# A change to a kernel

A Trainium2 kernel in raw Bass. Each change is traced through the code before it is run; then its result is given, and at the end why.

## The inputs

From the reference program:

~~~python
kernel_name = 'mk_conv_preact_d1_conv_nchw64_r2_bae7de'
_drawn_inputs = setup_inputs
def setup_inputs(seed: int=0):
    np.random.seed(seed)
    _w = jnp.asarray
    def _rec_inputs():
        import jax
        import jax.numpy as jnp
        _gk = jax.random.key(seed)
        x = -9.26e-05 + 0.9999 * jax.random.normal(jax.random.fold_in(_gk, 1), (16, 32, 96, 96), jnp.float32)
        return x
    x = _rec_inputs()
    def _L0_conv_setup():
        import jax, jax.numpy as jnp
        import numpy as np
        NUM_FEAT = 32
        N_EXPERTS = 7
        RES_SCALE = 1.0
        def _conv2d_same(x_nchw, w_oihw, b):
            y = jax.lax.conv_general_dilated(x_nchw, w_oihw, window_strides=(1, 1), padding='SAME', dimension_numbers=('NCHW', 'OIHW', 'NCHW'))
            return y + b[None, :, None, None]
        key = jax.random.key(seed)
        ks = jax.random.split(key, 12)
        B, C, H, W = (16, NUM_FEAT, 96, 96)
        s = 0.05
        inp = {'x': jax.random.normal(ks[0], (B, C, H, W), jnp.float32), 'conv1_w': jax.random.normal(ks[1], (C, C, 3, 3), jnp.float32) * s, 'conv1_b': jax.random.normal(ks[2], (C,), jnp.float32) * s, 'conv2_w': jax.random.normal(ks[3], (C, C, 3, 3), jnp.float32) * s, 'conv2_b': jax.random.normal(ks[4], (C,), jnp.float32) * s, 'experts_w1': jax.random.normal(ks[5], (N_EXPERTS, C, C, 3, 3), jnp.float32) * s, 'experts_b1': jax.random.normal(ks[6], (N_EXPERTS, C), jnp.float32) * s, 'experts_w2': jax.random.normal(ks[7], (N_EXPERTS, C, C, 3, 3), jnp.float32) * s, 'experts_b2': jax.random.normal(ks[8], (N_EXPERTS, C), jnp.float32) * s, 'gate_w': jax.random.normal(ks[9], (N_EXPERTS, C), jnp.float32) * (1.0 / np.sqrt(C)), 'gate_b': jax.random.normal(ks[10], (N_EXPERTS,), jnp.float32) * 0.01}
        return inp
    _L0_conv_all = _L0_conv_setup()
    _L0_conv_in = {k: v for k, v in _L0_conv_all.items() if k in ('conv1_w', 'conv1_b', 'conv2_w', 'conv2_b', 'experts_w1', 'experts_b1', 'experts_w2', 'experts_b2', 'gate_w', 'gate_b')}
    del _L0_conv_all
    return {'x': x, 'L0_conv_conv1_w': _L0_conv_in['conv1_w'], 'L0_conv_conv1_b': _L0_conv_in['conv1_b'], 'L0_conv_conv2_w': _L0_conv_in['conv2_w'], 'L0_conv_conv2_b': _L0_conv_in['conv2_b'], 'L0_conv_experts_w1': _L0_conv_in['experts_w1'], 'L0_conv_experts_b1': _L0_conv_in['experts_b1'], 'L0_conv_experts_w2': _L0_conv_in['experts_w2'], 'L0_conv_experts_b2': _L0_conv_in['experts_b2'], 'L0_conv_gate_w': _L0_conv_in['gate_w'], 'L0_conv_gate_b': _L0_conv_in['gate_b']}
def setup_inputs(seed=0):
    import zlib
    import numpy as np
    out = dict(_drawn_inputs(seed))
    spreads = {}
    factors = {'L0_conv_conv1_b': 3.598,
     'L0_conv_experts_b1': 8.0,
     'L0_conv_experts_b2': 5.905,
     'L0_conv_gate_w': 64.0,
     'L0_conv_gate_b': 36.976}
    for name, (base, spread) in spreads.items():
        noise = np.random.default_rng([zlib.crc32(name.encode()), seed]).standard_normal(out[name].shape)
        drawn = base * np.exp(spread * noise) if base else spread * noise
        out[name] = jnp.asarray(drawn.astype(out[name].dtype))
    for name, factor in factors.items():
        out[name] = (out[name] * factor).astype(out[name].dtype)
    return out
~~~

## The kernel

This version passes the check below. Parts that the changes do not touch are left out, as marked.

~~~python
from contextlib import ExitStack
import concourse.bass as bass
from concourse import mybir
F32 = mybir.dt.float32
F16 = mybir.dt.float16
ALU = mybir.AluOpType
ACT = mybir.ActivationFunctionType
AX_X = mybir.AxisListType.X
P = 128
EPS = 1e-5
WS = 16.0
HS = 0.25
STRAIGHT, CROSSED = 0, 1
HI, LO = 0, 1
PRODUCTS = ((HI, HI), (HI, LO), (LO, HI))
WSETS = 3
# ... lines 17 to 23 stand in the diff
        self.i, self.c = i, c
    def plus(self, n):
        return Sample(self.i, self.c + n)
    @property
    def number(self):
        return self.i * RING + self.c
    @property
    def parity(self):
        return self.c % 2
    @property
    def ring(self):
        return self.c % RING
    @property
    def lap(self):
        return self.i + self.c // RING
    def known(self, value):
        return isinstance(self.i, int) and self.number == value
    def at_least(self, value):
        if not isinstance(self.i, int):
            assert self.c >= value or self.c + (LAPS - 1) * RING < value
        return self.c >= value
def build(nc, x, w1, b1, w2, b2, ew1, eb1, ew2, eb2, gw, gb, out):
    N, C, H, W = x.shape
    E = ew1.shape[0]
    G = P // C
    NB = H // G
    NS = NB + 1
    RP = W + 2
    GRP = 5
    SPG = NS // GRP
    PIX = NB * W
    TAPS = 3 * 2 * C
    E1 = E + 1
    assert G == 4 and NS == GRP * SPG and SPG * W <= 512 and E1 == 8
    STAT = 6
    SC = PIX // STAT
    LOAD = 16 * G
    STORE = 2 * LOAD
    ctx = ExitStack()
    with ctx:
        def sb(name, shape, dt=F32):
            return ctx.enter_context(nc.sbuf_tensor(name, shape, dt))
        def sem(name):
            return ctx.enter_context(nc.semaphore(name))
        img = [sb(f"img{i}", [P, NB, W]) for i in range(RING)]
        xh = [sb(f"xh{i}", [P, NB, W]) for i in range(2)]
        a1 = [sb(f"a1_{i}", [P, 2, NB, RP], F16) for i in range(2)]
        c1 = [sb(f"c1_{i}", [P, 2, NS, RP], F16) for i in range(2)]
# ... lines 72 to 76 left out
        bank = sb("bank", [P, E1, 2, TAPS + 1])
        mix = sb("mix", [P, 2, 2, TAPS + 1])
        wts = [[sb(f"wts{i}_{k}", [P, 2, 2, TAPS], F16) for k in range(2)] for i in range(WSETS)]
# ... lines 80 to 82 left out
        ident = sb("ident", [P, P])
        pick = sb("pick", [P, C])
        same = sb("same", [P, P])
# ... lines 86 to 90 left out
        stats = [sb(f"stats{i}", [P, STAT, 6]) for i in range(RING)]
        mv = [sb(f"mv{i}", [P, 2]) for i in range(RING)]
        col = [sb(f"col{i}", [P, 16]) for i in range(RING)]
# ... lines 94 to 96 left out
        gate = [sb(f"gate{i}", [P, E]) for i in range(RING)]
        NUMBER, VEPS, NMEAN, RSTD, NBIAS, RS1, RB, B1, POOLED, NMAX, ESUM, RSUM, MEAN, VAR, SCALED, B2 = range(16)
        pg = [ctx.enter_context(nc.psum_tensor(f"pg{i}", [P, 512], F32)) for i in range(GRP)]
        pstat = ctx.enter_context(nc.psum_tensor("pstat", [P, 512], F32))
        pgate = ctx.enter_context(nc.psum_tensor("pgate", [P, 512], F32))
# ... lines 102 to 108 stand in the diff
        w_in = [sem(f"w_in{v}") for v in range(2)]
        s_in = sem("s_in")
        ident_ok = sem("ident_ok")
        table_ok = sem("table_ok")
        pads_ok = sem("pads_ok")
# ... lines 114 to 117 left out
        wt_ps = sem("wt_ps")
        wt_act = sem("wt_act")
        wt_dve = sem("wt_dve")
# ... lines 121 to 123 left out
        coef_ok = sem("coef_ok")
        xh_ok = sem("xh_ok")
        hi1_ok = sem("hi1_ok")
        lo1_ok = sem("lo1_ok")
        gwp_ok = sem("gwp_ok")
        gate_ps = sem("gate_ps")
        logit_ok = sem("logit_ok")
        expo_ok = sem("expo_ok")
        bias_ok = sem("bias_ok")
        mix_step = sem("mix_step")
        mix_ok = sem("mix_ok")
        whi_ok = sem("whi_ok")
        w_ok = sem("w_ok")
        res_ok = sem("res_ok")
        conv1_ps = sem("conv1_ps")
        hid_ok = sem("hid_ok")
        lo2_ok = sem("lo2_ok")
        conv2_ps = sem("conv2_ps")
        fin_ok = sem("fin_ok")
        dve_link = sem("dve_link")
# ... lines 144 to 150 left out
                self.eng.wait_ge(self.sem, self.base + self.n)
        def halves(t):
            return t[0:P // 2], t[P // 2:P]
        def g_parity(s, g):
# ... lines 155 to 160 stand in the diff
                assert t.c >= first and t.c + (LAPS - 1) * RING < N
                step(t, *args)
            elif first <= t.number < N:
                step(t, *args)
        def schedule(slot, eng, begin, first, last, link=None, per_slot=0):
# ... lines 166 to 168 left out
            with eng.Fori(0, LAPS) as i:
                if link:
                    link.base, link.n = i * (per_slot * RING) + start, 0
                for c in range(RING):
                    slot(Sample(i, first + c))
                if link:
                    assert link.n == per_slot * RING, link.n
            if link:
# ... lines 177 to 182 stand in the diff
            xv = x.rearrange("n c (k g) w -> n g c k w", g=G)
            ov = out.rearrange("n c (k g) w -> n g c k w", g=G)
            def load(t):
                if early(t):
                    for arrived, b0 in ((x_half[t.ring], 0), (x_in[t.ring], NB // 2)):
                        for g in range(G):
                            sp.dma_start(img[t.ring][g * C:(g + 1) * C, b0:b0 + NB // 2, :],
                                         xv[t.number, g, :, b0:b0 + NB // 2, :]).then_inc(arrived, 16)
                    return
                if not isinstance(t.i, int) or t.at_least(RING):
                    sp.wait_ge(stored[t.ring], STORE * (t.lap + 1))
                for g in range(G):
                    sp.dma_start(img[t.ring][g * C:(g + 1) * C, :, :],
                                 xv[t.number, g]).then_inc(x_in[t.ring], 16)
            def store(t, half):
# ... lines 198 to 201 left out
                for g0, g1 in pieces:
                    b0, b1 = g0 * SPG, min(g1 * SPG, NB)
                    sp.wait_ge(fin_ok, t.number * GRP + g1)
                    for g in range(G):
# ... lines 206 to 228 stand in the diff
        @block.tensor
        def _(pe):
            pe.wait_ge(ident_ok, 1)
            def transpose_table():
                pe.wait_ge(small_ok, 1)
                nc.tensor.transpose(pset[:, 0:32], small[:, :, :].rearrange("p g c -> p (g c)"),
                                    ident[0:32, 0:32]).then_inc(table_ps, 1)
            def transpose_kernels(n):
# ... lines 237 to 255 stand in the diff
            def gather_rows(t):
                pe.wait_ge(mv_ok, t.number + 1)
                nc.tensor.matmul(pstat[:, 0:3 * G], same[:, :],
                                 triples[t.parity][:, :, :].rearrange("p g a -> p (g a)"),
                                 start=True, stop=True).then_inc(rows_ps, 1)
            def logits(t):
                pe.wait_ge(gwp_ok, t.number + 1)
                if not t.known(0):
                    pe.wait_ge(logit_ok, t.number)
                nc.tensor.matmul(pgate[:, 0:E], ones[:, :], gwp[t.ring][:, :],
# ... lines 266 to 273 stand in the diff
                                pg[g][side * 64:side * 64 + 64, at:at + nb * W].rearrange("p (b w) -> p b w", w=W),
                                wts[s.c % WSETS][kind][:, v, weight, kw * 64:(kw + 1) * 64],
                                tile[:, image, b0:b0 + nb, kw:kw + W],
# ... lines 277 to 279 left out
            def conv1_sides(s, g):
                lo = g * SPG
                skip = 1 if g == 0 else 0
                return ((STRAIGHT, a1[s.parity], lo - 1 + skip, SPG - skip, skip * W),
# ... lines 284 to 314 stand in the diff
                    pe.wait_ge(hid_ok, (s.number + 1) * GRP + g + 1)
                n = min(SPG, NB - g * SPG)
# ... lines 317 to 336 stand in the diff
                run(conv1_group, s, 0, 2, 1)
# ... lines 338 to 344 stand in the diff
                run(conv2_group, s, -1, 0, 2)
                run(conv2_group, s, -1, 0, 3)
                run(conv2_group, s, -1, 0, 4)
            schedule(slot, pe, 1, 2, 16)
        @block.scalar
        def _(act):
            def load_kernels():
                for v, ew, bw in ((0, ew1, w1), (1, ew2, w2)):
                    kernels = ew.rearrange("e o c h w -> (e o) (c h w)")
                    act.dma_start(natural[:, v, 0, :], kernels[0:P, :]).then_inc(w_in[v], 16)
                    act.dma_start(natural[0:(E - 4) * C, v, 1, :], kernels[P:E * C, :]).then_inc(w_in[v], 16)
                    act.dma_start(natural[(E - 4) * C:P, v, 1, :],
                                  bw.rearrange("o c h w -> o (c h w)")).then_inc(w_in[v], 16)
            def copy_kernels(n):
                v, eg, part = n // 4, n // 2 % 2, n % 2
# ... lines 360 to 393 stand in the diff
                               mix[:, E % 2, :, 0:TAPS]).then_inc(whi_ok, 1)
            def hidden(s, g):
                c = col[s.ring]
                act.wait_ge(conv1_ps, s.number * GRP + g + 1)
                if not (s.known(0) and g < 2):
                    act.wait_ge(lo2_ok, s.number * GRP + g - 1)
                if g == 0 and s.at_least(2):
                    act.wait_ge(conv2_ps, (s.number - 1) * GRP)
                elif g == 0:
                    act.wait_ge(pads_ok, 2)
                j0, j1 = g * SPG, (g + 1) * SPG
                for o in (hid[g_parity(s, g)][:, :, :], a2[s.parity][:, HI, j0:j1, 1:1 + W]):
                    last = nc.scalar.activation(
                        o, pg[g][:, 0:SPG * W].rearrange("p (b w) -> p b w", w=W), ACT.Relu,
                        bias=c[:, B1:B1 + 1], scale=HS / WS)
                last.then_inc(hid_ok, 1)
            def cross2(t, half):
                if half == 1:
                    act.wait_ge(rim_ok, 2 * t.number + 1)
                else:
                    act.wait_ge(lo2_ok, (t.number + 1) * GRP)
                    if t.at_least(2):
                        act.wait_ge(conv2_ps, (t.number - 1) * GRP)
                d, a = (halves(k[t.parity])[half].rearrange("p a b w -> p a (b w)").bitcast(F32) for k in (c2, a2))
                first = (1 - half) * RP // 2
                last = nc.scalar.copy(d, a[:, :, first:first + NB * RP // 2])
# ... lines 420 to 438 stand in the diff
                run(hidden, s, 0, 0, 2)
                run(hidden, s, 0, 0, 3)
                run(normalise, s, 2, 2)
                run(hidden, s, 0, 0, 4)
                run(weights_high, s, 1, 2)
                run(high_part, s, 2, 2)
# ... lines 445 to 467 stand in the diff
                nc.vector.tensor_scalar(triples[t.parity][:, :, 2], row[:, 1, :], mv[t.ring][:, 1:2], None,
                                        ALU.mult).then_inc(mv_ok, 1)
            def channel_moments(t):
                c = col[t.ring]
                dve.wait_ge(rows_ps, t.number + 1)
                nc.vector.tensor_copy(c[:, NUMBER:NUMBER + 1], pstat[:, 0:1])
                link(nc.vector.bn_aggr(c[:, MEAN:VAR + 1], pstat[:, 0:3 * G]))
                nc.vector.tensor_scalar(c[:, NMEAN:NMEAN + 1], c[:, MEAN:MEAN + 1], -1.0, None, ALU.mult)
                nc.vector.tensor_scalar(c[:, VEPS:VEPS + 1], c[:, VAR:VAR + 1], EPS, None,
                                        ALU.add).then_inc(veps_ok, 1)
            def softmax_in(t):
                c = col[t.ring]
                dve.wait_ge(gate_ps, t.number + 1)
                link(nc.vector.scalar_tensor_tensor(out=logit[t.ring][:, :], in0=pgate[:, 0:E],
                                                    scalar=1.0 / G, in1=gbias[:, :],
                                                    op0=ALU.mult, op1=ALU.add))
                nc.vector.tensor_reduce(c[:, NMAX:NMAX + 1], logit[t.ring][:, :], AX_X, ALU.max,
                                        negate=True).then_inc(logit_ok, 1)
            def softmax_out(t):
                c = col[t.ring]
                dve.wait_ge(expo_ok, t.number + 1)
                link(nc.vector.reciprocal(c[:, RSUM:RSUM + 1], c[:, ESUM:ESUM + 1]))
# ... lines 490 to 512 stand in the diff
                for a, b in ((0, 1), (1, 0)):
                    last = nc.vector.tensor_copy(halves(cr)[a].rearrange("p v a b -> p (v a b)"),
                                                 halves(st)[b].rearrange("p v a b -> p (v a b)"))
                last.then_inc(w_ok, 1)
            def hidden_low(s, g):
                dve.wait_ge(hid_ok, s.number * GRP + g + 1)
                j0, j1 = g * SPG, (g + 1) * SPG
                nc.vector.tensor_tensor(a2[s.parity][:, LO, j0:j1, 1:1 + W], hid[g_parity(s, g)][:, :, :],
                                        a2[s.parity][:, HI, j0:j1, 1:1 + W], ALU.subtract).then_inc(lo2_ok, 1)
            def clear_rim(s, g):
                dve.wait_ge(lo2_ok, s.number * GRP + g + 1)
                p0, j = (P - 2 * C, 0) if g == 0 else (P - C, NS - 1)
                nc.vector.memset(a2[s.parity][p0:p0 + C, :, j, 1:1 + W], 0.0).then_inc(rim_ok, 1)
            def finish(s, g):
                dve.wait_ge(conv2_ps, s.number * GRP + g + 1)
                if g == 0:
                    dve.wait_ge(res_ok, s.number + 1)
                b0, b1 = g * SPG, min((g + 1) * SPG, NB)
                r = img[s.ring][:, b0:b1, :]
                nc.vector.scalar_tensor_tensor(
                    out=r, in0=pg[g][:, 0:(b1 - b0) * W].rearrange("p (b w) -> p b w", w=W),
                    scalar=1.0 / (WS * HS), in1=r, op0=ALU.mult, op1=ALU.add).then_inc(fin_ok, 1)
            def repeat_table():
                dve.wait_ge(s_in, 16 * 6)
                link(nc.vector.tensor_copy(small[:, 1, :], small[:, 0, :]))
                nc.vector.tensor_copy(small[:, 2:4, :], small[:, 0:2, :]).then_inc(small_ok, 1)
            def pad_kernels(v):
                dve.wait_ge(w_in[v], 16 * 3)
                for eg in range(2):
                    last = nc.vector.tensor_copy(padded[:, v, eg, :, 1:4, :],
                                             natural[:, v, eg, :].rearrange("p (c h w) -> p w h c", c=C, h=3))
                last.then_inc(padded_ok[v], 1)
            def row_constants():
# ... lines 546 to 551 left out
                for i in range(2):
                    last = nc.vector.tensor_copy(triples[i][:, :, 0], row[:, 1, :])
                link(last)
            def copy_table():
                dve.wait_ge(table_ps, 1)
                link(nc.vector.tensor_copy(table[:, :], pset[:, 0:3 * E + 2]))
                nc.vector.tensor_scalar(bank[:, :, :, TAPS:].rearrange("p e v a -> p v (e a)"),
                                        table[:, E:].rearrange("p (v e) -> p v e", v=2), WS, None,
                                        ALU.mult).then_inc(table_ok, 1)
            def copy_kernels(n):
                v, eg, part = n // 4, n // 2 % 2, n % 2
# ... lines 563 to 614 stand in the diff
                run(hidden_low, s, 0, 0, 0)
                run(aggregate, s, 2, 2)
                run(clear_rim, s, 0, 0, 0)
# ... lines 618 to 640 left out
        def _(pool):
# ... lines 642 to 653 left out
            nc.gpsimd.dma_start(gbias[:, :], gb.rearrange("(a e) -> a e", a=1).to_broadcast([P, E])).then_inc(s_in, 16)
            for straight, shifted in ((a1, c1), (a2, a2)):
                for i in range(2):
                    link(nc.gpsimd.memset(straight[i][:, :, :, 0:RP:RP - 1], 0.0))
                    last = nc.gpsimd.memset(shifted[i][:, :, 0:NS:NS - 1, :], 0.0)
                last.then_inc(pads_ok, 1)
            def coefficients(t):
# ... lines 661 to 663 left out
                nc.gpsimd.tensor_tensor(c[:, NBIAS:NBIAS + 1], c[:, NMEAN:NMEAN + 1], c[:, RSTD:RSTD + 1],
                                        ALU.mult).then_inc(coef_ok, 1)
# ... lines 666 to 668 left out
                link(nc.gpsimd.tensor_tensor(c[:, POOLED:POOLED + 1], c[:, SCALED:SCALED + 1],
                                             c[:, NBIAS:NBIAS + 1], ALU.add))
                if t.known(0):
# ... lines 672 to 687 stand in the diff
                link(nc.gpsimd.tensor_tensor(c[:, RB:RB + 1], c[:, B2:B2 + 1], c[:, NBIAS:NBIAS + 1], ALU.add))
            def residual(t):
                c = col[t.ring]
                for b0, b1 in ((0, NB // 2), (NB // 2, NB)):
                    last = nc.gpsimd.tensor_scalar(img[t.ring][:, b0:b1, :], img[t.ring][:, b0:b1, :],
# ... lines 693 to 707 stand in the diff
    import numpy as _np
    import concourse.bacc as _bacc
    from concourse import mybir as _mybir
# ... lines 711 to 722 left out
~~~

## The check

Each version is built for the chip and then run in the instruction-level simulator with its race detector on. The run must end, and the outputs must be finite and agree with the reference within bounds. A version can fail by a data race, a semaphore race, a deadlock, NaN or inf, wrong values, a read of memory that it has not written, or a refusal by the build. The simulator fills memory that was never written with NaN and refuses most reads of bytes that still belong to an earlier tile.

## Change 1, to the kernel above

~~~diff
--- before.py
+++ after.py
@@ -17,7 +17,7 @@
 RING = 6
 LAPS = 2
 EARLY = 2
-WARM = 7
+WARM = 8
 PARTS = 4
 class Sample:
     def __init__(self, i, c):
@@ -102,7 +102,11 @@
         pset = ctx.enter_context(nc.psum_tensor("pset", [P, 512], F32))
         x_in = [sem(f"x_in{i}") for i in range(RING)]
         crossed1 = [sem(f"crossed1_{i}") for i in range(RING)]
-        crossed1_high = [sem(f"crossed1_high{i}") for i in range(EARLY)]
+        crossed1_high = [[sem(f"crossed1_high{i}_{h}") for h in range(2)] for i in range(EARLY)]
+        crossed1_low = [sem(f"crossed1_low{i}") for i in range(EARLY)]
+        hi_half = sem("hi_half")
+        xh_half = sem("xh_half")
+        lo_half = sem("lo_half")
         crossed2 = sem("crossed2")
         stored = [sem(f"stored{i}") for i in range(RING)]
         x_half = [sem(f"x_half{i}") for i in range(EARLY)]
@@ -155,6 +159,10 @@
             return (s.c * GRP + g) % 2
         def early(t):
             return isinstance(t.i, int) and t.number < EARLY
+        def weight_sets(t, v=1):
+            return 2 * t.number + v + 1 if early(t) else t.number + EARLY + 1
+        def half_rows(h):
+            return h * NB // 2, (h + 1) * NB // 2
         def run(step, s, offset, first, *args):
             t = s.plus(offset)
             if not isinstance(t.i, int):
@@ -177,6 +185,8 @@
                 link.base, link.n = start + per_slot * RING * LAPS, 0
             for s in range(first + RING * LAPS, last + 1):
                 slot(Sample(0, s))
+        def kernels_ps(n):
+            return pg[n] if n < 4 else (pg[4], pset[:, P:], pgate[:, P:], pstat[:, P:])[n - 4]
         block = ctx.enter_context(nc.Block())
         @block.sync
         def _(sp):
@@ -206,23 +216,41 @@
                         sp.dma_start(ov[t.number, g, :, b0:b1, :],
                                      img[t.ring][g * C:(g + 1) * C, b0:b1, :]).then_inc(stored[t.ring], 16)
             def cross1(t):
-                if early(t):
-                    parts = ((hi1_ok, HI, LO, crossed1_high[t.ring]), (lo1_ok, LO, 2, crossed1[t.ring]))
+                sp.wait_ge(lo1_ok, t.number + 1)
+                for half, d0 in ((0, 0), (1, 1)):
+                    sp.dma_start(halves(c1[t.parity])[half][:, :, d0:d0 + NB, :].rearrange("p a b w -> p a (b w)"),
+                                 halves(a1[t.parity])[half].rearrange("p a b w -> p a (b w)")
+                                 ).then_inc(crossed1[t.ring], 16)
+            def cross1_early(t, part, h):
+                b0, b1 = half_rows(h)
+                if part == HI:
+                    sp.wait_ge((hi_half, hi1_ok)[h], t.number + 1)
+                    done = crossed1_high[t.ring][h]
                 else:
-                    parts = ((lo1_ok, HI, 2, crossed1[t.ring]),)
-                for ready, p0, p1, done in parts:
-                    sp.wait_ge(ready, t.number + 1)
-                    for half, d0 in ((0, 0), (1, 1)):
-                        sp.dma_start(halves(c1[t.parity])[half][:, p0:p1, d0:d0 + NB, :].rearrange("p a b w -> p a (b w)"),
-                                     halves(a1[t.parity])[half][:, p0:p1].rearrange("p a b w -> p a (b w)")
-                                     ).then_inc(done, 16)
+                    sp.wait_ge((lo_half, lo1_ok)[h], t.number + 1)
+                    done = (crossed1_low[t.ring], crossed1[t.ring])[h]
+                for half in range(2):
+                    sp.dma_start(halves(c1[t.parity])[half][:, part, half + b0:half + b1, :].rearrange("p b w -> p (b w)"),
+                                 halves(a1[t.parity])[half][:, part, b0:b1, :].rearrange("p b w -> p (b w)")
+                                 ).then_inc(done, 16)
             load(Sample(0, 0))
+            load(Sample(0, 1))
+            cross1_early(Sample(0, 0), HI, 0)
+            cross1_early(Sample(0, 0), HI, 1)
+            load(Sample(0, 2))
+            cross1_early(Sample(0, 0), LO, 0)
+            cross1_early(Sample(0, 0), LO, 1)
+            cross1_early(Sample(0, 1), HI, 0)
+            cross1_early(Sample(0, 1), HI, 1)
+            load(Sample(0, 3))
+            cross1_early(Sample(0, 1), LO, 0)
+            cross1_early(Sample(0, 1), LO, 1)
             def slot(s):
-                run(load, s, 2, 1)
-                run(cross1, s, 0, 0)
+                run(load, s, 2, 4)
+                run(cross1, s, 0, 2)
                 run(store, s, -2, 0, 0)
                 run(store, s, -2, 0, 1)
-            schedule(slot, sp, -2, 2, 17)
+            schedule(slot, sp, 2, 2, 17)
             for b in range(RING):
                 images = len(range(b, N, RING)) + (2 if b == (N - 1) % RING else 1)
                 sp.wait_ge(stored[b], STORE * images)
@@ -237,19 +265,17 @@
                 v, eg, part = n // 4, n // 2 % 2, n % 2
                 if n % 4 == 0:
                     pe.wait_ge(padded_ok[v], 1)
-                if n >= 4:
-                    pe.wait_ge(wt_act if n % 2 == 0 else wt_dve, (n - 4) // 2 + 1)
                 for j in range(3):
                     kw, row = divmod(part * 3 + j, 2)
                     last = nc.tensor.transpose(
-                        pg[n % 4][:, j * P:(j + 1) * P],
+                        kernels_ps(n)[:, j * P:(j + 1) * P],
                         padded[:, v, eg, kw, 1 - row:5 - row, :].rearrange("p h c -> p (h c)"),
                         ident[:, :])
                 last.then_inc(wt_ps, 1)
             def warm_up():
-                pe.wait_ge(whi_ok, 1)
+                pe.wait_ge(wt_dve, 2)
                 for _ in range(WARM):
-                    nc.tensor.matmul(pset[:, P:2 * P], ident[:, :], same[:, :], start=True, stop=True)
+                    nc.tensor.matmul(pg[3][:, 0:P], ident[:, :], same[:, :], start=True, stop=True)
             def wait_low_part(s):
                 pe.wait_ge(lo1_ok, s.number + 1)
                 pe.wait_ge(crossed1[s.ring], 32 * (s.lap + 1))
@@ -266,8 +292,6 @@
                                  start=True, stop=True).then_inc(gate_ps, 1)
             def products(v, s, g, pairs, *sides):
                 for image, weight in pairs:
-                    if early(s) and v == 0 and g == 0 and image == LO:
-                        wait_low_part(s)
                     for kw in range(3):
                         for side, (kind, tile, b0, nb, at) in enumerate(sides):
                             last = nc.tensor.matmul(
@@ -284,31 +308,36 @@
                         (CROSSED, c1[s.parity], lo, SPG, 0))
             def conv1_group(s, g):
                 if g == 0:
-                    pe.wait_ge(w_ok, s.number + 1)
-                    if early(s):
-                        pe.wait_ge(crossed1_high[s.ring], 32)
+                    pe.wait_ge(w_ok, weight_sets(s))
+                    wait_low_part(s)
+                pe.wait_ge(fin_ok, (s.number - 2) * GRP + g + 1)
+                products(0, s, g, PRODUCTS, *conv1_sides(s, g)).then_inc(conv1_ps, 1)
+            def early_conv1(s, g, part):
+                if part == HI:
+                    if g == 0:
+                        pe.wait_ge(w_ok, weight_sets(s, 0))
+                        pe.wait_ge(crossed1_high[s.ring][0], 32)
+                    elif g == 2:
+                        pe.wait_ge(crossed1_high[s.ring][1], 32)
+                    if s.known(0):
+                        pe.wait_ge(wt_act, 3 if g == GRP - 1 else 2)
                     else:
+                        pe.wait_ge(hid_ok, g + 1)
+                    products(0, s, g, PRODUCTS[:2], *conv1_sides(s, g))
+                else:
+                    if g == 0:
+                        pe.wait_ge(lo_half, s.number + 1)
+                        pe.wait_ge(crossed1_low[s.ring], 32)
+                    elif g == 2:
                         wait_low_part(s)
-                if s.at_least(2):
-                    pe.wait_ge(fin_ok, (s.number - 2) * GRP + g + 1)
-                else:
-                    pe.wait_ge(hid_ok, g + 1)
-                products(0, s, g, PRODUCTS, *conv1_sides(s, g)).then_inc(conv1_ps, 1)
-            def first_conv1():
-                s = Sample(0, 0)
-                pe.wait_ge(w_ok, 1)
-                pe.wait_ge(crossed1_high[0], 32)
-                pe.wait_ge(wt_act, 4)
-                pe.wait_ge(wt_dve, 4)
-                for g in range(GRP):
-                    products(0, s, g, PRODUCTS[:2], *conv1_sides(s, g))
-                for g in range(GRP):
                     products(0, s, g, PRODUCTS[2:], *conv1_sides(s, g)).then_inc(conv1_ps, 1)
             def conv2_group(s, g):
                 if g == 0:
                     pe.wait_ge(lo2_ok, (s.number + 1) * GRP)
                     pe.wait_ge(crossed2, s.number + 1)
                     pe.wait_ge(rim_ok, 2 * (s.number + 1))
+                    if early(s):
+                        pe.wait_ge(w_ok, weight_sets(s, 1))
                 if s.at_least(N - 1):
                     pe.wait_ge(fin_ok, (s.number - 1) * GRP + g + 1)
                 else:
@@ -317,20 +346,27 @@
                 products(1, s, g, PRODUCTS,
                       (CROSSED, c2[s.parity], g * SPG, n, 0),
                       (STRAIGHT, a2[s.parity], g * SPG + 1, n, 0)).then_inc(conv2_ps, 1)
-            for n in range(8):
+            for n in range(4):
                 transpose_kernels(n)
             gather_rows(Sample(0, 0))
             transpose_table()
             logits(Sample(0, 0))
+            for n in range(4, 8):
+                transpose_kernels(n)
+            warm_up()
+            for g in range(3):
+                early_conv1(Sample(0, 0), g, HI)
             gather_rows(Sample(0, 1))
+            for g in range(3, GRP):
+                early_conv1(Sample(0, 0), g, HI)
             logits(Sample(0, 1))
-            warm_up()
-            first_conv1()
-            conv1_group(Sample(0, 1), 0)
+            for g in range(GRP):
+                early_conv1(Sample(0, 0), g, LO)
+            for g in range(GRP):
+                early_conv1(Sample(0, 1), g, HI)
             gather_rows(Sample(0, 2))
-            conv1_group(Sample(0, 1), 1)
-            conv1_group(Sample(0, 1), 2)
-            conv1_group(Sample(0, 1), 3)
+            for g in range(GRP):
+                early_conv1(Sample(0, 1), g, LO)
             logits(Sample(0, 2))
             def slot(s):
                 run(conv1_group, s, 0, 2, 0)
@@ -338,7 +374,7 @@
                 run(conv1_group, s, 0, 2, 2)
                 run(conv1_group, s, 0, 2, 3)
                 run(gather_rows, s, 2, 3)
-                run(conv1_group, s, 0, 1, 4)
+                run(conv1_group, s, 0, 2, 4)
                 run(conv2_group, s, -1, 0, 0)
                 run(conv2_group, s, -1, 0, 1)
                 run(logits, s, 2, 3)
@@ -360,34 +396,43 @@
                 act.wait_ge(wt_ps, n + 1)
                 nc.scalar.mul(bank[:, 4 * eg:4 * eg + 4, v, part * 96:part * 96 + 96]
                               .rearrange("p e (j o) -> p e j o", j=3),
-                              pg[n % 4][:, 0:3 * P].rearrange("p (j e o) -> p e j o", j=3, e=4),
+                              kernels_ps(n)[:, 0:3 * P].rearrange("p (j e o) -> p e j o", j=3, e=4),
                               WS).then_inc(wt_act, 1)
+            def normal_rows(t, b0, b1):
+                c = col[t.ring]
+                return nc.scalar.activation(xh[t.parity][:, b0:b1, :], img[t.ring][:, b0:b1, :], ACT.Identity,
+                                            bias=c[:, NBIAS:NBIAS + 1], scale=c[:, RSTD:RSTD + 1])
             def normalise(t):
-                c = col[t.ring]
                 act.wait_ge(coef_ok, t.number + 1)
-                if t.at_least(2):
-                    act.wait_ge(lo1_ok, t.number - 1)
-                nc.scalar.activation(xh[t.parity][:, :, :], img[t.ring][:, :, :], ACT.Identity,
-                                     bias=c[:, NBIAS:NBIAS + 1], scale=c[:, RSTD:RSTD + 1]).then_inc(xh_ok, 1)
+                act.wait_ge(lo1_ok, t.number - 1)
+                normal_rows(t, 0, NB).then_inc(xh_ok, 1)
+            def normalise_early(t, h):
+                normal_rows(t, *half_rows(h)).then_inc((xh_half, xh_ok)[h], 1)
             def high_rows(t, b0, b1):
                 c = col[t.ring]
                 return nc.scalar.activation(a1[t.parity][:, HI, b0:b1, 1:1 + W], img[t.ring][:, b0:b1, :],
                                             ACT.Identity, bias=c[:, NBIAS:NBIAS + 1], scale=c[:, RSTD:RSTD + 1])
             def high_part(t):
                 act.wait_ge(coef_ok, t.number + 1)
-                if t.at_least(2):
-                    act.wait_ge(conv1_ps, (t.number - 1) * GRP)
-                else:
+                act.wait_ge(conv1_ps, (t.number - 1) * GRP)
+                high_rows(t, 0, NB).then_inc(hi1_ok, 1)
+            def high_early(t, h):
+                if h == 0:
+                    act.wait_ge(coef_ok, t.number + 1)
                     act.wait_ge(pads_ok, 1)
-                high_rows(t, 0, NB).then_inc(hi1_ok, 1)
+                high_rows(t, *half_rows(h)).then_inc((hi_half, hi1_ok)[h], 1)
             def exponentials(t):
                 act.wait_ge(logit_ok, t.number + 1)
                 c = col[t.ring]
                 nc.scalar.activation(expo[t.ring][:, :], logit[t.ring][:, :], ACT.Exp,
                                      bias=c[:, NMAX:NMAX + 1],
                                      accum_out=c[:, ESUM:ESUM + 1]).then_inc(expo_ok, 1)
+            def weights_high_early(t, v):
+                act.wait_ge(mix_ok, weight_sets(t, v))
+                nc.scalar.copy(wts[t.c % WSETS][STRAIGHT][:, v, HI, :],
+                               mix[:, E % 2, v, 0:TAPS]).then_inc(whi_ok, 1)
             def weights_high(t):
-                act.wait_ge(mix_ok, t.number + 1)
+                act.wait_ge(mix_ok, weight_sets(t))
                 if t.at_least(WSETS):
                     act.wait_ge(conv2_ps, (t.number - WSETS + 1) * GRP)
                 nc.scalar.copy(wts[t.c % WSETS][STRAIGHT][:, :, HI, :],
@@ -420,19 +465,34 @@
                 if half == 1:
                     last.then_inc(crossed2, 1)
             load_kernels()
-            for n in range(0, 8, 2):
-                copy_kernels(n)
-            act.wait_ge(coef_ok, 1)
-            act.wait_ge(pads_ok, 1)
-            high_rows(Sample(0, 0), 0, NB // 2)
+            copy_kernels(0)
+            copy_kernels(2)
+            high_early(Sample(0, 0), 0)
             exponentials(Sample(0, 0))
-            high_rows(Sample(0, 0), NB // 2, NB).then_inc(hi1_ok, 1)
-            normalise(Sample(0, 0))
-            weights_high(Sample(0, 0))
+            high_early(Sample(0, 0), 1)
+            normalise_early(Sample(0, 0), 0)
+            weights_high_early(Sample(0, 0), 0)
+            normalise_early(Sample(0, 0), 1)
+            copy_kernels(4)
+            copy_kernels(6)
+            high_early(Sample(0, 1), 0)
+            high_early(Sample(0, 1), 1)
             exponentials(Sample(0, 1))
-            high_part(Sample(0, 1))
-            normalise(Sample(0, 1))
-            weights_high(Sample(0, 1))
+            weights_high_early(Sample(0, 0), 1)
+            hidden(Sample(0, 0), 0)
+            normalise_early(Sample(0, 1), 0)
+            hidden(Sample(0, 0), 1)
+            normalise_early(Sample(0, 1), 1)
+            weights_high_early(Sample(0, 1), 0)
+            hidden(Sample(0, 0), 2)
+            hidden(Sample(0, 0), 3)
+            hidden(Sample(0, 0), 4)
+            normalise(Sample(0, 2))
+            high_part(Sample(0, 2))
+            weights_high_early(Sample(0, 1), 1)
+            cross2(Sample(0, 0), 0)
+            cross2(Sample(0, 0), 1)
+            exponentials(Sample(0, 2))
             def slot(s):
                 run(hidden, s, 0, 0, 0)
                 run(hidden, s, 0, 0, 1)
@@ -445,23 +505,28 @@
                 run(cross2, s, 0, 0, 0)
                 run(cross2, s, 0, 0, 1)
                 run(exponentials, s, 2, 2)
-            schedule(slot, act, 0, 2, 15)
+            schedule(slot, act, 1, 2, 15)
         @block.vector
         def _(dve):
             link = Link(dve, dve_link)
             nc.vector.memset(ones[:, :], 1.0)
             nc.vector.memset(padded[:, :, :, :, 0:5:4, :].rearrange("p v e k h c -> p (v e k) h c"), 0.0)
+            def bn_rows(t, j0, j1):
+                flat = img[t.ring][:, :, :].rearrange("p b w -> p (b w)")
+                for j in range(j0, j1):
+                    last = nc.vector.bn_stats(stats[t.ring][:, j, :], flat[:, j * SC:(j + 1) * SC])
+                return last
             def statistics(t):
                 if early(t):
                     dve.wait_ge(x_half[t.ring], LOAD)
-                else:
-                    dve.wait_ge(x_in[t.ring], LOAD * (t.lap + 1))
-                flat = img[t.ring][:, :, :].rearrange("p b w -> p (b w)")
-                for j in range(STAT):
-                    if early(t) and j == STAT // 2:
-                        dve.wait_ge(x_in[t.ring], LOAD)
-                    last = nc.vector.bn_stats(stats[t.ring][:, j, :], flat[:, j * SC:(j + 1) * SC])
-                link(last)
+                dve.wait_ge(x_in[t.ring], LOAD * (t.lap + 1))
+                link(bn_rows(t, 0, STAT))
+            def statistics_first(h):
+                t = Sample(0, 0)
+                dve.wait_ge((x_half, x_in)[h][t.ring], LOAD)
+                last = bn_rows(t, h * STAT // 2, (h + 1) * STAT // 2)
+                if h == 1:
+                    link(last)
             def aggregate(t):
                 link(nc.vector.bn_aggr(mv[t.ring][:, :], stats[t.ring][:, :, :].rearrange("p a b -> p (a b)")))
                 nc.vector.tensor_scalar(triples[t.parity][:, :, 1], row[:, 0, :], mv[t.ring][:, 0:1], None, ALU.mult)
@@ -490,23 +555,50 @@
                 link(nc.vector.tensor_scalar(gate[t.ring][:, 0:E], expo[t.ring][:, :], c[:, RSUM:RSUM + 1], None,
                                              ALU.mult))
             def mixture(t, e):
-                if e == 0 and t.known(0):
-                    dve.wait_ge(wt_act, 4)
-                    dve.wait_ge(table_ok, 1)
                 if e > 0:
-                    dve.wait_ge(mix_step, t.number * (E - 1) + e)
+                    dve.wait_ge(mix_step, (t.number + EARLY) * (E - 1) + e)
                 nc.vector.scalar_tensor_tensor(
                     out=mix[:, (e + 1) % 2, :, :], in0=bank[:, e, :, :], scalar=gate[t.ring][:, e:e + 1],
                     in1=bank[:, E, :, :] if e == 0 else mix[:, e % 2, :, :],
                     op0=ALU.mult, op1=ALU.add).then_inc(mix_step if e < E - 1 else mix_ok, 1)
+            def mixture_early(t, v, e):
+                if e == 0 and t.known(0):
+                    dve.wait_ge(wt_act, 2 * v + 2)
+                    dve.wait_ge(wt_dve, 2 * v + 2)
+                    dve.wait_ge(table_ok, 1)
+                if e > 0:
+                    dve.wait_ge(mix_step, (2 * t.number + v) * (E - 1) + e)
+                nc.vector.scalar_tensor_tensor(
+                    out=mix[:, (e + 1) % 2, v, :], in0=bank[:, e, v, :], scalar=gate[t.ring][:, e:e + 1],
+                    in1=bank[:, E, v, :] if e == 0 else mix[:, e % 2, v, :],
+                    op0=ALU.mult, op1=ALU.add).then_inc(mix_step if e < E - 1 else mix_ok, 1)
+            def bias(t, v):
+                c = col[t.ring]
+                mixed = mix[:, E % 2, v, TAPS:TAPS + 1]
+                if v == 0:
+                    nc.vector.tensor_scalar(c[:, B1:B1 + 1], mixed, HS / WS, None, ALU.mult)
+                else:
+                    nc.vector.tensor_scalar(c[:, B2:B2 + 1], mixed, 1.0 / WS, None, ALU.mult).then_inc(bias_ok, 1)
             def biases(t):
-                dve.wait_ge(mix_ok, t.number + 1)
-                c = col[t.ring]
-                mixed = mix[:, E % 2, :, TAPS:TAPS + 1]
-                nc.vector.tensor_scalar(c[:, B1:B1 + 1], mixed[:, 0, :], HS / WS, None, ALU.mult)
-                nc.vector.tensor_scalar(c[:, B2:B2 + 1], mixed[:, 1, :], 1.0 / WS, None, ALU.mult).then_inc(bias_ok, 1)
+                dve.wait_ge(mix_ok, weight_sets(t))
+                bias(t, 0)
+                bias(t, 1)
+            def weights_early(t, v):
+                dve.wait_ge(whi_ok, weight_sets(t, v))
+                st, cr = wts[t.c % WSETS][STRAIGHT], wts[t.c % WSETS][CROSSED]
+                link(nc.vector.tensor_tensor(st[:, v, LO, :], mix[:, E % 2, v, 0:TAPS], st[:, v, HI, :], ALU.subtract))
+                for a, b in ((0, 1), (1, 0)):
+                    last = nc.vector.tensor_copy(halves(cr)[a][:, v].rearrange("p a b -> p (a b)"),
+                                                 halves(st)[b][:, v].rearrange("p a b -> p (a b)"))
+                last.then_inc(w_ok, 1)
+            def mix_and_bias(t, v, e0, e1):
+                for e in range(e0, e1):
+                    mixture_early(t, v, e)
+                if e1 == E:
+                    dve.wait_ge(mix_ok, weight_sets(t, v))
+                    bias(t, v)
             def weights(t):
-                dve.wait_ge(whi_ok, t.number + 1)
+                dve.wait_ge(whi_ok, weight_sets(t))
                 st, cr = wts[t.c % WSETS][STRAIGHT], wts[t.c % WSETS][CROSSED]
                 link(nc.vector.tensor_tensor(st[:, :, LO, :], mix[:, E % 2, :, 0:TAPS], st[:, :, HI, :],
                                              ALU.subtract))
@@ -563,52 +655,51 @@
                 dve.wait_ge(wt_ps, n + 1)
                 ins = nc.vector.tensor_scalar(bank[:, 4 * eg:4 * eg + 4, v, part * 96:part * 96 + 96]
                                               .rearrange("p e (j o) -> p e j o", j=3),
-                                              pg[n % 4][:, 0:3 * P].rearrange("p (j e o) -> p e j o", j=3, e=4),
+                                              kernels_ps(n)[:, 0:3 * P].rearrange("p (j e o) -> p e j o", j=3, e=4),
                                               WS, None, ALU.mult)
                 ins.then_inc(wt_dve, 1)
-                if n == 7:
-                    dve.wait_ge(wt_dve, 4)
+            first, second, third = Sample(0, 0), Sample(0, 1), Sample(0, 2)
             row_constants()
+            statistics_first(0)
             pad_kernels(0)
+            statistics_first(1)
+            aggregate(first)
+            repeat_table()
             copy_kernels(1)
+            channel_moments(first)
             copy_kernels(3)
+            copy_table()
             pad_kernels(1)
+            softmax_in(first)
+            softmax_out(first)
+            mix_and_bias(first, 0, 0, E)
+            weights_early(first, 0)
+            statistics(second)
+            aggregate(second)
             copy_kernels(5)
             copy_kernels(7)
-            statistics(Sample(0, 0))
-            aggregate(Sample(0, 0))
-            repeat_table()
-            channel_moments(Sample(0, 0))
-            copy_table()
-            statistics(Sample(0, 1))
-            softmax_in(Sample(0, 0))
-            aggregate(Sample(0, 1))
-            softmax_out(Sample(0, 0))
-            mixture(Sample(0, 0), 0)
-            mixture(Sample(0, 0), 1)
-            channel_moments(Sample(0, 1))
-            for e in range(2, E):
-                mixture(Sample(0, 0), e)
-            biases(Sample(0, 0))
-            softmax_in(Sample(0, 1))
-            weights(Sample(0, 0))
-            softmax_out(Sample(0, 1))
-            for e in range(E):
-                mixture(Sample(0, 1), e)
-            biases(Sample(0, 1))
-            weights(Sample(0, 1))
-            statistics(Sample(0, 2))
-            aggregate(Sample(0, 2))
-            hidden_low(Sample(0, 0), 0)
-            channel_moments(Sample(0, 2))
-            clear_rim(Sample(0, 0), 0)
-            hidden_low(Sample(0, 0), 1)
-            hidden_low(Sample(0, 0), 2)
-            hidden_low(Sample(0, 0), 3)
-            hidden_low(Sample(0, 0), 4)
-            clear_rim(Sample(0, 0), GRP - 1)
+            channel_moments(second)
+            mix_and_bias(first, 1, 0, 5)
+            softmax_in(second)
+            mix_and_bias(first, 1, 5, E)
+            softmax_out(second)
+            mix_and_bias(second, 0, 0, E)
+            hidden_low(first, 0)
+            weights_early(second, 0)
+            weights_early(first, 1)
+            statistics(third)
+            hidden_low(first, 1)
+            aggregate(third)
+            clear_rim(first, 0)
+            hidden_low(first, 2)
+            channel_moments(third)
+            hidden_low(first, 3)
+            hidden_low(first, 4)
+            clear_rim(first, GRP - 1)
+            mix_and_bias(second, 1, 0, E)
+            softmax_in(third)
+            weights_early(second, 1)
             statistics(Sample(0, 3))
-            softmax_in(Sample(0, 2))
             def slot(s):
                 run(finish, s, -2, 0, 4)
                 run(statistics, s, 2, 4)
@@ -672,16 +763,20 @@
                     pool.wait_ge(table_ok, 1)
                 nc.gpsimd.tensor_tensor(gwp[t.ring][:, :], table[:, 0:E],
                                         c[:, POOLED:POOLED + 1].to_broadcast([P, E]), ALU.mult).then_inc(gwp_ok, 1)
-            def low_part(t, q0, q1):
-                for q in range(q0, q1):
+            def low_part(t):
+                for q in range(PARTS):
                     b0, b1 = q * NB // PARTS, (q + 1) * NB // PARTS
-                    if q == 0:
+                    if early(t) and q < PARTS // 2:
+                        pool.wait_ge(hi_half, t.number + 1)
+                        pool.wait_ge(xh_half, t.number + 1)
+                    elif q == (PARTS // 2 if early(t) else 0):
                         pool.wait_ge(hi1_ok, t.number + 1)
                         pool.wait_ge(xh_ok, t.number + 1)
                     last = nc.gpsimd.tensor_tensor(a1[t.parity][:, LO, b0:b1, 1:1 + W], xh[t.parity][:, b0:b1, :],
                                                    a1[t.parity][:, HI, b0:b1, 1:1 + W], ALU.subtract)
-                if q1 == PARTS:
-                    last.then_inc(lo1_ok, 1)
+                    if early(t) and q == PARTS // 2 - 1:
+                        last.then_inc(lo_half, 1)
+                last.then_inc(lo1_ok, 1)
             def residual_bias(t):
                 c = col[t.ring]
                 pool.wait_ge(bias_ok, t.number + 1)
@@ -693,15 +788,18 @@
                                                    c[:, RS1:RS1 + 1], c[:, RB:RB + 1], ALU.mult, ALU.add)
                 last.then_inc(res_ok, 1)
             coefficients(Sample(0, 0))
+            low_part(Sample(0, 0))
             coefficients(Sample(0, 1))
-            low_part(Sample(0, 0), 0, PARTS)
-            low_part(Sample(0, 1), 0, PARTS)
+            residual_bias(Sample(0, 0))
+            low_part(Sample(0, 1))
+            residual(Sample(0, 0))
+            coefficients(Sample(0, 2))
             def slot(s):
                 run(residual_bias, s, 0, 0)
-                run(low_part, s, 1, 2, 0, PARTS)
+                run(low_part, s, 1, 2)
                 run(coefficients, s, 2, 2)
                 run(residual, s, 0, 0)
-            schedule(slot, pool, 0, 2, 15, link, 4)
+            schedule(slot, pool, 1, 2, 15, link, 4)
 _INS = ["x"] + [f"L0_conv_{n}" for n in ("conv1_w", "conv1_b", "conv2_w", "conv2_b", "experts_w1", "experts_b1",
                                          "experts_w2", "experts_b2", "gate_w", "gate_b")]
 def kernel(**inputs):
~~~

### Trace

1. The hunks, in order.
- Constants and semaphores: `WARM` goes from 7 to 8. `crossed1_high` becomes 2x2, and `crossed1_low`, `hi_half`, `xh_half` and `lo_half` are added.
- Helpers `weight_sets`, `half_rows`, `kernels_ps`: batches 4..7 go to pg[4], pset[:,P:], pgate[:,P:], pstat[:,P:].
- SP: early c1 copies split by part and row half; loads 1..3 move to the prologue; the schedule starts at 2.
- PE: `early_conv1`, a new prologue order, `warm_up` in pg[3], a w_ok wait in `conv2_group`.
- ACT: halves for a1/xh, per-v weights, hidden(0) in the prologue.
- DVE: statistics halves, per-v mixing, bias and weights, new order.
- Pool: `low_part` signals a half; slot 0 is unrolled.

2. SP counts. `cross1_early` issues two DMAs of 16, so each part and row half reaches 32. crossed1[0] gets 32 from LO half 1 and 32 more from `cross1` at lap 1, matching `32 * (s.lap + 1)`. Loads 0..3 are in the prologue and `run(load, s, 2, 4)` starts with 4. In the Fori, c=2..7 gives loads 4..9, and 9+6=15<16. Slot 2 stores sample 0. Nothing is skipped or doubled.

3. Do groups 0 and 1 read only the first row half? NB=24 and SPG=5. The halves are rows 0..11 and 12..23. c1 receives 0..11 in the lower partitions and 1..12 in the upper; row 0 there is a memset pad behind `pads_ok`. g=0 reads a1 0..3 and c1 0..4; g=1 reads a1 4..8 and c1 5..9. g=2 reads a1 9..13 and c1 10..14, and `elif g == 2` waits for the second half. The LO branch has the same shape, with `wait_low_part` at g=2. Closed.

4. PSUM reuse of pg. `warm_up` writes pg[3] after wt_dve>=2, the copies of batches 1 and 3. Conv g=0..3 waits wt_act>=2 (batches 0 and 2); g=4 waits 3 (batch 4, pg[4]). Sample 1 HI waits `hid_ok` g+1, so ACT has read pg[g]. conv2(0,g) waits hid_ok 5+g+1. conv1(2,g) waits fin_ok g+1. The HI/LO split keeps each group in its own bank; the start-flag lines are left out, but the former `first_conv1` used the same split through `products`.

5. Weight sets. mix_ok runs (0,v0)=1, (0,v1)=2, (1,v0)=3, (1,v1)=4; whi_ok in ACT's order is the same. On DVE, w_ok is raised for (0,v0), then (1,v0), then (0,v1). Can conv2(0), waiting for 2, read v1 of set 0 too early? PE has already passed w_ok>=3 for sample 1's conv1, which covers both. conv2(1) runs inside the Fori, where `early(s)` is False, so it has no own wait; `conv1_group(2)` ahead of it in slot 2 waits w_ok>=5. Closed.

6. The mix buffer. E=7, so the result is in slot 1. `mix_and_bias(second, 0, ...)` writes only v=0, while `weights_early(first, 1)` still reads v=1. Before v=0 is rewritten, `weights_early(first, 0)` waited whi_ok 1. Before v=1 is rewritten, whi_ok 2 was waited. mix_step takes 6 per set: thresholds (2n+v)*6+e, then (t+2)*6+e, which is 24+e for sample 2. B1 is written ahead of the w_ok that conv1 needs; B2 raises bias_ok 1, 2.

7. Deadlock, first stretch. PE transposes 0..3, then gather 0, table, logits 0. These need `padded_ok[0]`, mv_ok 1, small_ok, and gwp_ok via table_ok; DVE provides each before waiting on a later PE step. Batches 4..7 need padded_ok[1], before softmax_in on DVE. HI(0) needs w_ok 1, from mix v0 and ACT's copy after `normalise_early(…, 0)`. gather 1 needs mv_ok 2, raised before DVE waits for batches 5 and 7. logits 1 needs gwp_ok 2, and Pool's low_part(0) needs only ACT steps already issued.

8. Deadlock, second stretch. PE HI(1,4) needs hid_ok 5. hidden(0,4) waits lo2_ok>=3, and hidden_low(0,2) stands before `channel_moments(third)`. gather 2 then follows, giving coef_ok 3 to ACT's normalise(2). Pool's coefficients(2) comes after low_part(1), whose xh_ok 2 ACT raised earlier. weights_high_early(1,1) needs mix_ok 4, which DVE reaches after clear_rim. No cycle.

9. ACT and Pool reuse. normalise(2) waits lo1_ok>=1, so xh[0] is free. high_part(2) waits conv1_ps>=5, so a1[0] and its copies are free. residual(0) overwrites img[0] after low_part(0) waited hi1_ok and xh_ok. low_part parts 0,1 cover rows 0..11, and lo_half is raised on the second. ACT and Pool schedules start at 1, and slot 0's steps are all in the prologues. DVE's prologue holds the same steps as before, so its unseen schedule call still fits.

10. Bytes of the shared banks. pset, pgate and pstat columns 128..511 take exactly 384 fp32. Small results use 0:32, 0:8 and 0:12. No bytes overlap. PE starts batch 5 after logits(0), hence after gwp_ok and table_ok, so copy_table has read pset. Likewise channel_moments(0) has read pstat.

11. Is each bank also kept apart between engines? Batch 6 writes pgate[:,P:] with no wait on logit_ok 1, while softmax_in(first) reads pgate[:,0:E]. logits(1) writes pgate with no wait on wt_act 4. gather_rows(1) writes pstat while copy_kernels(7), later than mv_ok 2 on DVE, may read it. The Trainium skill's PSUM page says two engines in one bank and quadrant at one time collide even at disjoint columns. So the order is not enforced here.

12. Would they overlap in time? padded_ok[1] releases PE and, next on DVE, softmax_in, an 8-column read; PE has six fp32 transposes to do before batch 6. After w_ok 1, PE runs 36 matmuls of up to 480 columns, about 7 us at the tensor page's warm rate, before gather 1. DVE needs about 4 us for six bn_stats of 384, the aggregate and two copies. ACT's copy of batch 6 comes right after its transposes, long before logits(1). An overlap is unlikely, and the bytes are disjoint, so a detector that compares bytes finds nothing. One that demands an order per bank would object.

13. Other checks. Seven extra semaphores are small against the 256 on the core, of which some are reserved. The per-v APs (`halves(cr)[a][:, v]`, `bank[:, e, v, :]`) are plain slices. The statistics halves cover 3*384=1152=12*96 pixels, exactly each loaded half.

14. Forecast. Values, counts and waits agree. The riskiest new access is batch 6 in pgate beside softmax_in's read: no wait orders them, and only disjoint columns and the six preceding transposes keep them apart. A pass is more likely than not, with a bank-level race as the rival.

Verdict before the run: it passes the check (chance of passing: 70 in 100).

### Result

The version failed with a data race.

~~~text
PsumBankConflict: PSUM bank conflict (core 0): DVE READ(pgate) and the earlier PE WRITE(pgate) both use PSUM bank 6, partitions 0-31, and nothing orders them: the earlier instruction is PE instruction #24 and engine DVE is only synchronized with PE instructions through #15.
Prior Instruction I-628 :  PE Matmult out=[dt.float32@pgate_set+384:[[512, 128], [1, 128]]] in=[dt.float32@ident_set:[[128, 128], [1, 128]], dt.float32@padded_set+1632:[[1920, 128], [1, 128]]] start_tensor_calc=True stop_tensor_calc=True is_transpose=True tile_size=(128, 128) tile_position=(0, 0)  update:S[wt_ps]++1
Current Instruction I-3382 : DVE TensorScalarPtr wait:S[gate_ps]>=1 out=[dt.float32@logit0_set:[[7, 128], [1, 7]]] in=[dt.float32@pgate_set:[[512, 128], [1, 7]], 0.25, dt.float32@gbias_set:[[7, 128], [1, 7]]] op0=AluOpType.mult reverse0=False op1=AluOpType.add reverse1=False apply_transpose=False is_tensor_scalar_addr=False is_scalar_tensor_tensor=True is_tensor_tensor_scan=False negate_second_output=False  update:S[dve_link]++1
~~~

## Trying a fix

Step 11 found it: PE #24 ends batch 6 in `pgate`, bank 6, while the read in `softmax_in(first)` knows PE only through #15, `logits(0)`. The repair orders batch 6 after `logit_ok` 1, and step 11's other two pairs by `wt_dve` 4 and `wt_act` 4.

~~~diff
--- before.py
+++ after.py
@@ -266,4 +266,6 @@
                 if n % 4 == 0:
                     pe.wait_ge(padded_ok[v], 1)
+                if n == 6:
+                    pe.wait_ge(logit_ok, 1)
                 for j in range(3):
                     kw, row = divmod(part * 3 + j, 2)
@@ -357,7 +359,9 @@
             for g in range(3):
                 early_conv1(Sample(0, 0), g, HI)
+            pe.wait_ge(wt_dve, 4)
             gather_rows(Sample(0, 1))
             for g in range(3, GRP):
                 early_conv1(Sample(0, 0), g, HI)
+            pe.wait_ge(wt_act, 4)
             logits(Sample(0, 1))
             for g in range(GRP):
~~~

With the three waits added, every pair that shares `pgate` or `pstat` is ordered. `logit_ok` 1 needs only `logits(0)`, already issued; `wt_dve` 4 and `wt_act` 4 need batches 4 to 7, issued before `warm_up`. No cycle appears and no count changes. `pset` is ordered through `table_ok` and `gwp_ok`. The remaining risk is a second fault in the reordered prologue or an unseen schedule line that this early stop hid. Chance of passing: 86 in 100.

The patched version passed the check.

The pass confirms that nothing else printed or unprinted stopped the patched version in the simulator; it was not run on a chip. The patch cures the fault: three waits order step 11's shared-bank accesses, and the packing of batches stays. No run tested the `wt_dve` 4 and `wt_act` 4 waits alone. Given up is PE's freedom to start batches 6 and 7, and `warm_up` behind them, before `softmax_in(first)` has read the logits. PE also no longer starts `gather_rows(Sample(0, 1))` before DVE has copied batch 7, or `logits(Sample(0, 1))` before ACT has copied batch 6.

## Why change 1 failed

The deciding rule is in the message and in the Trainium skill's PSUM page: accesses by two engines are guarded by bank and quadrant, not by address. Before the change, `transpose_kernels` wrote only `pg[n % 4]`, so no kernel batch shared a bank with the logits or the statistics.

On a chip, accesses that overlap in time raise `PSUM_COLLISION` and can give the read wrong data, by that page. Whether these two would overlap was not run.

The trace in hindsight. Step 11 found the pair and the rule. Step 12 then discounted it: "An overlap is unlikely, and the bytes are disjoint, so a detector that compares bytes finds nothing." It named a detector that demands an order per bank, but the verdict judged a pass more likely. Estimated durations are not an order. Step 14 rested on the same judgement. Step 10's disjoint columns are true but do not decide.

Step 12 also says that ACT's copy of batch 6 comes right after its transposes. In the code that copy stands behind `exponentials(Sample(0, 0))` and `weights_high_early(Sample(0, 0), 0)`, which wait for `logit_ok` 1 and `mix_ok` 1. Steps 10 and 12 give the logits eight columns; `pgate[:, 0:E]` has seven. The other pairs of step 11, `logits(1)` against the ACT copy of batch 6 and `gather_rows(1)` against `copy_kernels(7)`, are real by the printed waits. The patched version keeps the shared banks and gives each of these pairs a wait.

To carry over. When a change packs a second use into unused columns of a PSUM bank, list every pair of accesses by different engines to that bank and quadrant, reads included, and find a semaphore chain for each. Disjoint columns and estimated timing close none of them.
